# A change to a kernel

A Trainium2 kernel in raw Bass. Each change is traced through the code before it is run; then its result is given, and at the end why.

## The inputs

From the reference program:

~~~python
kernel_name = 'mk_adj_preln_d4_adj_512_2d96b9'
~~~

The reference program's inputs, by name, type and shape:

~~~text
x: float32 [3327, 512]
adj: int32 [3327, 3327]
L0_gnn_W_self: float32 [512, 512]
L0_gnn_b_self: float32 [512]
L0_gnn_W_nb: float32 [512, 512]
L0_gnn_b_nb: float32 [512]
L0_gnn_W_comb: float32 [1024, 512]
L0_gnn_b_comb: float32 [512]
L1_gnn_W: float32 [8, 512, 64]
L1_gnn_a: float32 [8, 128]
L2_gnn_W: float32 [4, 128, 128]
L2_gnn_a: float32 [4, 256]
L3_gnn_W: float32 [512, 512]
L3_gnn_a1: float32 [512]
L3_gnn_a2: float32 [512]
~~~

## The kernel

This version passes the check below. Parts that the changes do not touch are left out, as marked.

~~~python
import concourse.bass as bass
from concourse import mybir
from contextlib import ExitStack
N, D, P = 3327, 512, 128
NT = 26
NEG = -9000000000000000.0
HEADS = [1, 8, 4, 1]
FP32 = mybir.dt.float32
I32 = mybir.dt.int32
ALU = mybir.AluOpType
ACT = mybir.ActivationFunctionType
AX = mybir.AxisListType
class Turns:
    def __init__(self, nc, ctx, name):
        self.sems = {(e, n): ctx.enter_context(nc.semaphore(f"{name}_{e}{n}")) for e in ENGINES for n in (1, 16)}
        self.items = []
        self.last = None
    def turn(self, engine, fn, amount=1):
        item = {"engine": engine, "fn": fn, "amount": amount, "wait": None, "to": None}
        if self.last is not None:
            n = self.last["amount"]
            self.last["to"] = item["wait"] = self.sems[engine, n]
        self.items.append(item)
        self.last = item
    def dma(self, fn):
        self.turn("sync", fn, 16)
    def loop(self, count, body):
# ... lines 28 to 36 left out
        after = {"engine": "sync", "fn": None, "amount": 1, "wait": None, "to": None}
# ... lines 38 to 49 left out
                e.wait_ge(item["wait"], 16 if item["wait"] is self.sems[name, 16] else 1)
                e.sem_clear(item["wait"])
# ... lines 52 to 57 left out
ENGINES = ["sync", "tensor", "vector", "scalar", "gpsimd"]
def rsqrt_steps(y, var, hv, t, wide=False):
    guess = float(0x5F3759DF - (1 << 30) - (1 << 22))
    yield lambda e: e.tensor_scalar(hv, var, 1e-5, -0.5, ALU.add, ALU.mult)
    yield lambda e: e.tensor_scalar(y.bitcast(I32), hv.bitcast(I32), -0.5, guess, ALU.mult, ALU.add)
    for _ in range(3):
        if wide:
            yield lambda e: e.tensor_tensor(t, y, y, ALU.mult)
            yield lambda e: e.tensor_tensor(t, t, hv, ALU.mult)
            yield lambda e: e.scalar_tensor_tensor(y, t, 1.5, y, ALU.add, ALU.mult)
        else:
            yield lambda e: e.tensor_scalar(t, hv, y, y, ALU.mult, ALU.mult)
            yield lambda e: e.tensor_scalar(y, t, 1.5, y, ALU.add, ALU.mult)
def chain_dense(T, nc, g, dr):
    f = g["f"]
    ident, ps, ps2, ps3 = g["ident"], g["ps"], g["ps2"], g["ps3"]
    WE = g["WE"]
    hT = f(0, 4 * N).rearrange("p (k n) -> p k n", n=N)
    WH = f(13312, 26 * D).rearrange("p (t o) -> p t o", o=D)
    base = 13312 * 2
    DB, U = f(base, N), f(base + 3328, N)
    ADJ = f(base + 6656, N).bitcast(I32)
    V = f(base + 9984, N)
    PT = f(base + 13312, NT * P).rearrange("p (t i) -> p t i", i=P)
# ... lines 82 to 85 left out
    XT, YT, VT, H, HT, BI = (f(b2 + D * k, D) for k in range(6))
    W = f(b2 + 3328, 4 * D).rearrange("p (k o) -> p k o", k=4)
    W2 = f(b2 + 3328 + 4 * D, 4 * D).rearrange("p (k o) -> p k o", k=4)
    st = g["small"]
    WDB = f(x0, 4 * P).rearrange("p (k i) -> p k i", i=P)
    def at(e, i):
        return bass.ds(nc.s_assert_within(i * P - ((i + 7) >> 5), 0, N - P, skip_runtime_bounds_check_because="i < 26"), P)
# ... lines 93 to 108 left out
    for l in range(4):
        NH, F = HEADS[l], D // HEADS[l]
        T.dma(lambda e, i, l=l: e.dma_start(W.rearrange("p k o -> p (k o)"), dr["PW"][0 if l == 0 else l + 1]))
# ... lines 112 to 124 left out
            def tr(e, i):
                for k in range(4):
                    last = e.transpose(ps[:, k * P:(k + 1) * P], H[:, k * P:(k + 1) * P], ident)
                return last
# ... lines 129 to 132 left out
            def product(w, n, to):
                def mm(e, i):
                    for k in range(4):
                        last = e.matmul(ps[:, 0:n], HT[:, k * P:(k + 1) * P], w(k), start=k == 0, stop=k == 3)
                    return last
                T.turn("tensor", mm)
# ... lines 139 to 160 left out
                    def db(e, i, j=j, n=n):
                        for k in range(4):
                            last = e.matmul(ps[:, 0:n], WDB[:, k, :], hT[:, k, j:j + n], start=k == 0, stop=k == 3)
                        return last
# ... lines 165 to 189 left out
                    def tr(e, i, js=js, c=c):
                        for j, n in js:
                            last = e.transpose(ps[0:n, (j - c) * P:(j - c + 1) * P], U[:, j * P:j * P + n], ident)
                        return last
# ... lines 194 to 200 left out
                def mm(e, i):
                    for j in range(NT):
                        n = min(P, N - j * P)
                        last = e.matmul(ps2[:, 0:F], PT[0:n, j, :], WH[0:n, j, h * F:(h + 1) * F],
                                        start=j == 0, stop=j == NT - 1)
                    return last
# ... lines 207 to 212 left out
FP16 = mybir.dt.float16
U8 = mybir.dt.uint8
U32 = mybir.dt.uint32
NC = 5
NK = 16
SEG = 416
NSEG = 8
HALF = 256
ROW = 2 * HALF + 8
WIDE = 2 * HALF + 16
FAR = 4096.0
class Queues:
    def __init__(self, nc, ctx):
        self.nc, self.ctx = nc, ctx
        self.sem = {e: ctx.enter_context(nc.semaphore(f"q_{e}")) for e in ENGINES[1:]}
        self.count = dict.fromkeys(self.sem, 0)
        self.slots = {}
        self.marks = {}
        self.items = {e: [] for e in ENGINES}
    def op(self, engine, fn, key=None):
        if key is not None:
            self.count[engine] += 1
            assert key not in self.marks, key
            self.marks[key] = (self.sem[engine], self.count[engine])
        self.items[engine].append((fn, self.sem[engine] if key is not None else None, 1))
    def dma(self, engine, fn, slot, key):
        if slot not in self.slots:
            self.slots[slot] = [self.ctx.enter_context(self.nc.semaphore(f"d_{slot}")), 0]
        s = self.slots[slot]
        s[1] += 16
        self.marks[key] = (s[0], s[1])
        self.items[engine].append((fn, s[0], 16))
    def wait(self, engine, *keys):
        for key in keys:
            self.items[engine].append((None, key, 0))
    def emit(self, e, name):
        met = {}
        for fn, x, n in self.items[name]:
            if fn is None:
                sem, value = self.marks[x]
                if met.get(id(sem), 0) < value:
                    met[id(sem)] = value
                    e.wait_ge(sem, value)
            else:
                last = fn(e)
                if x is not None:
                    last.then_inc(x, n)
class Thread:
    def __init__(self, a=0.0, b=1.0):
        self.a, self.b = a, b
        self.ops = []
    def __call__(self, fn, *after, key=None, dep=True):
        self.ops.append((fn, after, key, dep))
def merged(Q, *threads):
    threads = [t for t in threads if t.ops]
    at = sorted((t.a + (t.b - t.a) * (n + 0.5) / len(t.ops), k, n) for k, t in enumerate(threads) for n in range(len(t.ops)))
    if Q.count["vector"]:
        Q.wait("vector", merged.last)
    last = {}
    for _, k, n in at:
        fn, after, key, dep = threads[k].ops[n]
        if dep and n:
            Q.wait("vector", last[k])
        Q.wait("vector", *after)
        last[k] = ("v", Q.count["vector"])
        Q.op("vector", fn, last[k])
        if key is not None:
            Q.marks[key] = Q.marks[last[k]]
        merged.last = last[k]
def sparse(Q, nc, g, dr):
    f, psum = g["f"], g["psum"]
    ident, WE = g["ident"], g["WE"]
    V, S, T, G, SP = "vector", "scalar", "tensor", "gpsimd", "sync"
    HALFROW = NSEG * SEG // 2
    NG = 4
    at = [0]
    def take(n, shape=None, dt=None):
        v = f(at[0], n)
        at[0] += n
        if dt is not None:
            v = v.bitcast(dt)
        return v if shape is None else v.rearrange(shape[0], **shape[1])
    X = take(NT * D, ("p (t o) -> p t o", dict(o=D)))
    SbW, STbW = take(NT * 160), take(NT * 160)
    Sb, STb = (v.bitcast(U8).rearrange("p (t e) -> p t e", t=NT) for v in (SbW, STbW))
    K1 = take(NT * 20, ("p (t c k) -> p t c k", dict(c=NC, k=NK)), U8)
    WLF = [take(4 * WIDE) for _ in range(2)]
    W0 = [w[:, 0:4 * D].rearrange("p (k o) -> p k o", k=4) for w in WLF]
    WL = [w.rearrange("p (k a o) -> p k a o", k=4, a=2) for w in WLF]
    IDX = take(NT * 6, ("p (t c) -> p t c", dict(c=6)), U32)
    SM = take(2 * NT * 16, ("p (a t h) -> p a t h", dict(a=2, h=16)))
    R = take(NT * 18, ("p (t c) -> p t c", dict(c=18)))
    NEGM = take(NT * NK, ("p (t k) -> p t k", dict(k=NK)))
    DEG, END, FL, RDEG, HS = take(NT), take(NT), take(NT), take(NT), take(4 * NT, ("p (k t) -> p k t", dict(k=4)))
    UPPER = take(P)
    I128, K16, EC, ROWID = take(P), take(NK), take(NC), take(1)
    hsum, mrow = take(4), take(ROW)
    small = [take(20) for _ in range(2)]
    fl = take(4)
    H = take(D)
    HT = [take(D, ("p (k i) -> p k i", dict(k=4))) for _ in range(2)]
    WO = [take(WIDE) for _ in range(2)]
    shared = at[0]
    ADJ = [take(N + 1) for _ in range(2)]
    S1, S2 = (take(4 * D, ("p (k o) -> p k o", dict(k=4))) for _ in range(2))
    PA, PB = (v[:, NT * 160 - 4 * D:].rearrange("p (k o) -> p k o", k=4) for v in (SbW, STbW))
    FREE = (NT * 160 - 4 * D) // 160
    AB = WO[1][:, 0:D]
    IO = take(HALFROW // 2, None, FP16)
    MARK = [take(HALFROW, None, FP16) for _ in range(2)]
    CAND, CAND2 = take(64), take(64)
    VO = take(D)
    tmp16 = take(NK)
    kk, colf, z5 = take(NC), take(NC), take(NC)
    tmp80 = take(NC * NK, ("p (c k) -> p c k", dict(c=NC)))
    E640, A640, STF = take(640), take(320, None, FP16), take(640)
    ST6, MV = take(NT * 6, ("p (t c) -> p t c", dict(c=6))), take(NT * 2, ("p (t c) -> p t c", dict(c=2)))
    RS, NM, HV, TT = take(NT), take(NT), take(NT), take(NT)
    assert at[0] <= g["arena_words"], at[0]
    at[0] = shared
    GB = [take(NC * WIDE, ("p (c o) -> p c o", dict(c=NC))) for _ in range(NG)]
    ST32 = take(640)
    SEL = [g["sel"][:, k, :] for k in range(3)] + [take(640)]
    DK = take(NC * NK * 8)
    EM = take(NK * 8)
    U5 = take(NC * 8, ("p (c h) -> p c h", dict(c=NC)))
    Y = take(D)
    VT = [take(D) for _ in range(2)]
    Y2 = VT[0]
    rden, u8 = take(8), take(8)
    assert at[0] <= g["arena_words"], at[0]
    p_q, p_ell, p_t, p_small = psum[:, 0, 0:80], psum[:, 0, 128:256], psum[:, 1, :], psum[:, 4, :]
    p_prep, p_bias = [psum[:, 5, :], psum[:, 6, :]], psum[:, 7, :]
    p_list, p_own = psum[:, 0, 0:NC * 18], [psum[:, 2, :], psum[:, 3, :]]
    p_num = [psum[:, 2:4, :], psum[:, 4:6, :]]
    p_wh = psum[:, 6:8, 0:HALF + 8]
    def rows(t):
        return min(P, N - t * P)
    def parts(t):
        return [(0, P)] if t < NT - 1 else [(0, 112), (112, rows(t))]
    def pool(fn, key, *after):
        if pool.last:
            Q.wait(G, pool.last)
        Q.wait(G, *after)
        Q.op(G, fn, key)
        pool.last = key
    pool.last = None
    def iota(out, pattern, base, mult, key):
        pool(lambda e: e.iota(out, pattern=pattern, base=base, channel_multiplier=mult,
                              allow_small_or_imprecise_dtypes=True), key)
    def pieces(engine, dst, src, t, slot, key):
        keys = []
        for q, (a, b) in enumerate(parts(t)):
            Q.dma(engine, lambda e, a=a, b=b: e.dma_start(dst(a, b), src(a, b)), f"{slot}_{q}", (*key, q))
            keys.append((*key, q))
        return keys
    def done(key, t):
        return [(*key, q) for q in range(len(parts(t)))]
    def load_adj(t):
        if t >= 2:
            Q.wait(SP, ("mark", t - 2))
        if t == NT - 1:
            Q.wait(SP, "adjpad")
        buf = ADJ[t % 2].bitcast(I32)
        pieces(SP, lambda a, b: buf[a:b, 0:N], lambda a, b: dr["adj"][t * P + a:t * P + b, :], t, f"adj{t % 2}", ("adj", t))
    def weights(l, key):
        slot, which = (l + 1) % 2, l + 1
        Q.wait(SP, ("pwout", which), *([("pwout", 0), ("pwout", 1)] if l < 3 else []))
        src = dr["PW"][which].rearrange("p (k a o) -> p k a o", k=4, a=2)
        for a in range(2):
            Q.dma(SP, lambda e, a=a: e.dma_start(WL[slot][:, :, a, 0:HALF], src[:, :, a, :]), f"wl{slot}{a}", (*key, a))
    def natural(x):
        return x.rearrange("(k p) o -> p k o", p=P)
    def prep_load(fn, slot, key, *after, engine=G):
        Q.wait(engine, *after)
        Q.dma(engine, fn, slot, key)
    def prep_loads(which):
        w, b = (("W_nb", "b_nb"), ("W_self", "b_self"))[which]
        half = D * (1 - which)
        engine = G if which else SP
        prep_load(lambda e: e.dma_start(PA, natural(dr[w])), f"pa{which}", ("pal", which), *([("ptr", 0, 3)] if which else []), engine=engine)
        prep_load(lambda e: e.dma_start(PB, natural(dr["W_comb"][half:half + D, :])), f"pb{which}", ("pbl", which),
                  *([("pbias", 0)] if which else []), engine=engine)
        prep_load(lambda e: e.dma_start(g["bcol"], dr[b].rearrange("(k p) -> p k", p=P), allow_slow_non_contiguous=True),
                  f"pbc{which}", ("pbc", which), *([("pbias", 0)] if which else []), engine=engine)
# ... lines 398 to 416 left out
    pool(lambda e: e.memset(WEall, 0.0), "we0")
    Q.dma(SP, lambda e: e.dma_start(g["brow"][0:1, 1, :], dr["b_comb"].rearrange("(a n) -> a n", a=1)), "bcomb", "bcomb")
    load_adj(0)
    prep_loads(0)
    load_adj(1)
    Q.dma(SP, lambda e: e.dma_start(X[:, 0:13, :], dr["x"][0:13 * P, :].rearrange("(t p) o -> p t o", p=P)), "xa", "xa")
    Q.wait(SP, "mrow0")
    Q.dma(SP, lambda e: e.dma_start(dr["T"][0][N:N + 1, :], mrow[0:1, 0:D]), "zero", "zero")
    def late_loads():
        Q.dma(SP, lambda e: e.dma_start(X[:, 13:25, :], dr["x"][13 * P:25 * P, :].rearrange("(t p) o -> p t o", p=P)), "xb", "xb")
        Q.wait(SP, "xpad")
        pieces(SP, lambda a, b: X[a:b, NT - 1, :], lambda a, b: dr["x"][(NT - 1) * P + a:(NT - 1) * P + b, :], NT - 1, "xc", ("xc",))
    def first_norm(t0, t1, key, *after):
        v = Thread()
        for t in range(t0, t1):
            v(lambda e, t=t: e.bn_stats(ST6[:, t, :], X[:, t, :]), *(after if t == t0 else []), dep=False)
        for t in range(t0, t1):
            v(lambda e, t=t: e.bn_aggr(MV[:, t, :], ST6[:, t, :]), dep=t == t0)
        for fn in rsqrt_steps(RS[:, t0:t1], MV[:, t0:t1, 1], HV[:, t0:t1], TT[:, t0:t1], True):
            v(fn)
        v(lambda e: e.scalar_tensor_tensor(NM[:, t0:t1], MV[:, t0:t1, 0], -1.0, RS[:, t0:t1], ALU.mult, ALU.mult), key=key)
        return v
    def prep_bank(key, fn, after, out):
        bank = p_prep[len(prep_bank.keys) % 2]
        if len(prep_bank.keys) >= 2:
            Q.wait(T, prep_bank.keys[-2])
        Q.wait(T, *after)
        for c in range(4):
            Q.op(T, lambda e, c=c: fn(e, bank, c), key if c == 3 else None)
        Q.wait(S, key, *out[2])
        Q.op(S, lambda e: e.activation(out[1], bank, ACT.Copy), out[0])
        prep_bank.keys.append(out[0])
    prep_bank.keys = []
    def prep_transposed(name, src, dst, loaded, free):
        for k in range(4):
            prep_bank(("ptr", name, k),
                      lambda e, bank, c, k=k: e.transpose(bank[:, c * P:(c + 1) * P], src[:, c, k * P:(k + 1) * P], ident),
                      [loaded, "ident"], (("pc", name, k), dst[:, k, :], free))
    def prep_product(which, k):
        prep_bank(("pm", which, k),
                  lambda e, bank, c: e.matmul(bank, S1[:, c, k * P:(k + 1) * P], PB[:, c, :], start=c == 0, stop=c == 3),
                  [("pc", which, 3), ("pbl", which)], (("pw", which, k), W0[which][:, k, :], []))
        if k == 3:
            Q.marks["w", 10 * which] = Q.marks["pw", which, 3]
    def prep_bias(which):
        Q.wait(T, ("pbc", which), ("pbl", which))
        for c in range(4):
            Q.op(T, lambda e, c=c: e.matmul(p_bias[0:1, :], g["bcol"][:, c:c + 1], PB[:, c, :], start=which == 0 and c == 0,
                                            stop=False), ("pbias", which) if c == 3 else None)
        if which:
            Q.wait(T, "bcomb", "ones")
            Q.op(T, lambda e: e.matmul(p_bias[0:1, :], g["ones"][0:1, 0:1], g["brow"][0:1, 1, :], start=False, stop=True), "pbsum")
            Q.wait(S, "pbsum")
            Q.op(S, lambda e: e.activation(g["brow"][0:1, 0, :], p_bias[0:1, :], ACT.Copy), "bias")
    def prep_out(which):
        src = W0[which] if which < 2 else S1
        prep_load(lambda e: e.dma_start(dr["PW"][which], src.rearrange("p k o -> p (k o)")), f"pw{which}", ("pwout", which),
                  *([("pw", which, 3)] if which < 2 else []))
    def prep_scores(l, s, *ready):
        NH, F = HEADS[l], D // HEADS[l]
        if l < 3:
            src = dr[f"a{l}"][:, s * F:(s + 1) * F].rearrange("(q h) o -> q h o", q=1)
        else:
            src = dr[f"a3{s}"].rearrange("(q h o) -> q h o", q=1, h=1)
        prep_load(lambda e: e.dma_start(AB.rearrange("p (h o) -> p h o", h=NH), src.broadcast_to([P, NH, F])), "ab", ("ab", l, s))
        pool(lambda e: e.tensor_tensor(S2, S1, AB.unsqueeze(1).broadcast_to([P, 4, D]), ALU.mult), ("pmul", l, s),
             ("ab", l, s), *ready)
    def prep_reduce(l, s):
        v = Thread()
        NH, F = HEADS[l], D // HEADS[l]
        v(lambda e: e.tensor_reduce(WE[:, l - 1, :, 8 - 8 * s:8 - 8 * s + NH], S2.rearrange("p k (h o) -> p k h o", o=F), AX.X, ALU.add),
          ("pmul", l, s), "we0", key=("pred", l, s))
        return v
    def prep_later():
        prep_out(0)
        prep_out(1)
        Q.wait(G, "bias")
        Q.dma(G, lambda e: e.dma_start(dr["PB"], g["brow"][0:1, 0, :]), "pbout", "pbout")
        for h in range(8):
            prep_load(lambda e, h=h: e.dma_start(S1[:, :, h * 64:(h + 1) * 64], natural(dr["W1"][h])), f"s1_{h}", ("s1", h),
                      ("pm", 1, 3))
        prep_scores(1, 0, *[("s1", h) for h in range(8)], ("pm", 1, 3))
        prep_out(2)
        Q.wait(G, ("pmul", 1, 0))
        prep_scores(1, 1, ("pred", 1, 0))
        raw = S2[:, 0, :].rearrange("p (h o) -> p h o", h=4)
        prep_load(lambda e: e.dma_start(raw, dr["W2"].rearrange("h p o -> p h o")), "w2", "w2", ("pred", 1, 1))
        parts4 = [[(0, 1), (1, -1), (2, -1), (3, -1)], [(1, 1), (0, 1), (3, -1), (2, 1)],
                  [(2, 1), (3, 1), (0, 1), (1, -1)], [(3, 1), (2, -1), (1, 1), (0, 1)]]
        for q in range(4):
            for b in range(4):
                c, sign = parts4[q][b]
                dst = S1[:, b, :].rearrange("p (h q o) -> p h q o", h=4, q=4)[:, :, q, :]
                pool(lambda e, dst=dst, c=c, sign=sign: e.tensor_scalar(dst, raw[:, :, c * 32:(c + 1) * 32], float(sign), None, ALU.mult),
                     ("ham", q, b), "w2", ("pwout", 2))
        Q.wait(G, ("ham", 3, 3))
        prep_out(3)
        prep_scores(2, 0)
        Q.wait(G, ("pmul", 2, 0))
        prep_scores(2, 1, ("pred", 2, 0))
        prep_load(lambda e: e.dma_start(S2, natural(dr["W3"])), "w3", "w3", ("pred", 2, 1))
        prep_scores(3, 0, ("pc", 3, 3))
        prep_out(4)
        Q.wait(G, ("pmul", 3, 0))
        prep_scores(3, 1, ("pred", 3, 0))
    def node_h(t, m, scale, bias, *after):
        n = rows(t)
        Q.wait(S, *after)
        if m:
            Q.wait(S, ("tr", m - 1))
        Q.op(S, lambda e: e.activation(H[0:n, :], X[0:n, t, :], ACT.Relu, bias=bias[0:n, :], scale=scale[0:n, :]), ("h", m))
    def node_tr(t, m):
        n = rows(t)
        Q.wait(T, ("h", m))
        if m:
            Q.wait(T, ("ht", m - 1))
        for k in range(4):
            Q.op(T, lambda e, k=k: e.transpose(p_t[:, k * P:k * P + n], H[0:n, k * P:(k + 1) * P], ident[0:n, 0:n]),
                 ("tr", m) if k == 3 else None)
    def node_ht(t, m, sums):
# ... lines 537 to 545 left out
        else:
            Q.op(S, lambda e: e.activation(ht[:, :, 0:n], p_t.rearrange("p (k i) -> p k i", k=4)[:, :, 0:n], ACT.Copy),
                 ("ht", m))
    def mark(t):
        Q.wait(S, *done(("adj", t), t), ("mark0", t % 2))
        if t >= 2:
            Q.wait(S, ("scan", t - 2))
        Q.op(S, lambda e: e.activation(MARK[t % 2][:, 0:N], ADJ[t % 2].bitcast(I32)[:, 0:N], ACT.Sign), ("mark", t))
    def scan(t):
        v = Thread()
        mk = MARK[t % 2]
        v(lambda e: e.tensor_tensor(mk.rearrange("p (a n) -> p a n", a=2), mk.rearrange("p (a n) -> p a n", a=2),
                                    IO.unsqueeze(1).broadcast_to([P, 2, HALFROW]), ALU.mult), ("mark", t), "io")
        for s in range(NSEG):
            v(lambda e, s=s: e.max(CAND[:, s * 8:s * 8 + 8], mk[:, s * SEG:(s + 1) * SEG]), dep=s == 0,
              key=("scan", t) if s == NSEG - 1 else None)
        r = R[:, t, :]
        v(lambda e: e.tensor_scalar(CAND2[:, 32:64], CAND[:, 32:64], 0.0, float(HALFROW), ALU.is_gt, ALU.mult))
        v(lambda e: e.tensor_reduce(FL[:, t:t + 1], CAND.rearrange("p (s k) -> p s k", k=8)[:, :, 7], AX.X, ALU.max), dep=False)
        v(lambda e: e.tensor_tensor(CAND[:, 32:64], CAND[:, 32:64], CAND2[:, 32:64], ALU.add))
        v(lambda e: e.max(r[:, 0:8], CAND))
        v(lambda e: e.match_replace(CAND2, r[:, 0:8], CAND, 0.0))
        v(lambda e: e.max(r[:, 8:16], CAND2))
        v(lambda e: e.tensor_scalar(tmp16, r[:, 0:16], 0.0, 0.0, ALU.is_gt, ALU.add, accum_out=DEG[:, t:t + 1]))
        v(lambda e: e.tensor_scalar(tmp16[:, 0:1], DEG[:, t:t + 1], 0.0, float(N + 1), ALU.is_equal, ALU.mult))
        v(lambda e: e.tensor_scalar(DEG[:, t:t + 1], DEG[:, t:t + 1], 1.0, None, ALU.max), key=("deg", t))
        v(lambda e: e.tensor_tensor(r[:, 0:1], r[:, 0:1], tmp16[:, 0:1], ALU.add), dep=False)
        v(lambda e: e.tensor_copy(r[:, 17:18], ROWID), "rowid", dep=False)
        v(lambda e: e.tensor_scalar(NEGM[:, t, :], K16, DEG[:, t:t + 1], -1e30, ALU.is_ge, ALU.mult), "k16",
          key=("r", t))
        return v
    def off(t):
        Q.wait(T, ("deg", t), "upper")
        if t:
            Q.wait(T, ("end", t - 1))
        Q.op(T, lambda e: e.matmul(p_small[:, 0:1], UPPER, DEG[:, t:t + 1], start=True, stop=True), ("off", t))
    def spread(t):
        v = Thread(0.3, 0.8)
        r = R[:, t, :]
        v(lambda e: e.tensor_copy(r[:, 16:17], p_small[:, 0:1]), ("off", t), ("r", t))
        v(lambda e: e.tensor_tensor(END[:, t:t + 1], DEG[:, t:t + 1], p_small[:, 0:1], ALU.add), key=("end", t), dep=False)
        v(lambda e: e.tensor_scalar(A640, E640, r[:, 16:17], None, ALU.is_ge), "e640")
        v(lambda e: e.scalar_tensor_tensor(STF, E640, END[:, t:t + 1], A640, ALU.is_lt, ALU.mult),
          *([("stb", t - 1), ("edges", t - 1)] if t else []), key=("stf", t))
        return v
    def lists(t):
        v = Thread(0.25, 1.0)
        pe = p_list.rearrange("p (c k) -> p c k", k=18)
        v(lambda e: e.tensor_tensor(kk, EC, pe[:, :, 16], ALU.subtract), ("edges", t), "ec")
        v(lambda e: e.tensor_tensor(K1[:, t, :, :], K16.unsqueeze(1).broadcast_to([P, NC, NK]),
                                    kk.unsqueeze(2).broadcast_to([P, NC, NK]), ALU.is_equal))
        v(lambda e: e.tensor_tensor(Sb[:, t, :].rearrange("p (c i) -> p c i", c=NC), I128.unsqueeze(1).broadcast_to([P, NC, P]),
                                    pe[:, :, 17:18].broadcast_to([P, NC, P]), ALU.is_equal), "i128",
          *([("pm", 1, 3), ("pbias", 1)] if t >= FREE else []), dep=False)
        v(lambda e: e.tensor_tensor(tmp80, K1[:, t, :, :], pe[:, :, 0:NK], ALU.mult), key=("sb", t))
        v(lambda e: e.tensor_reduce(colf, tmp80, AX.X, ALU.add))
        v(lambda e: e.tensor_scalar(z5, colf, 0.0, FAR, ALU.is_equal, ALU.mult))
        v(lambda e: e.scalar_tensor_tensor(IDX[:, t, 0:NC], colf, -1.0, z5, ALU.add, ALU.add), key=("idx", t))
        return v
    def edges(t):
        Q.wait(T, ("stf", t))
        if t:
            Q.wait(T, ("sb", t - 1))
        for c in range(NC):
            Q.op(T, lambda e, c=c: e.matmul(p_list[:, c * 18:(c + 1) * 18], STF[:, c * P:(c + 1) * P], R[:, t, :], start=True, stop=True),
                 ("edges", t) if c == NC - 1 else None)
    def stb(t):
        Q.wait(S, ("stf", t), *([("pm", 1, 3), ("pbias", 1)] if t >= FREE else []))
        Q.op(S, lambda e: e.activation(STb[:, t, :], STF, ACT.Copy), ("stb", t))
    def own(t, which, part):
        n = rows(t)
        key = ("pa", "pb")[which]
        dst = p_own[which]
        if part == 0:
            Q.wait(T, ("ht", t), ("w", 10 * which), "bias", "ones")
            if t:
                Q.wait(T, (("wo", "vo")[which], t - 1))
        for k in (2 * part, 2 * part + 1):
            last = k == 3 and which == 0
# ... lines 625 to 629 left out
    def own_out(t, which):
        n = rows(t)
        buf = VO if which else WO[0]
        dst = p_own[which]
        name = ("tout", "vout")[which]
        Q.wait(S, (("pa", "pb")[which], t))
        if t:
            Q.wait(S, *done((name, 0, t - 1), t - 1))
        Q.op(S, lambda e: e.activation(buf[0:n, 0:D], dst[0:n, :], ACT.Copy), (("wo", "vo")[which], t))
        Q.wait(SP, (("wo", "vo")[which], t))
        to = dr["V"] if which else dr["T"][0]
        pieces(SP, lambda a, b: to[t * P + a:t * P + b, :], lambda a, b: buf[a:b, 0:D], t, name, (name, 0, t))
    def first_h(t):
        node_h(t, t, RS[:, t:t + 1], NM[:, t:t + 1], "ln0a" if t < 13 else "ln0b")
    def unit(t, which, part):
        if t == 0 and which == part == 0:
            first_h(0)
            node_tr(0, 0)
            node_ht(0, 0, False)
        own(t, which, part)
        if part:
            own_out(t, which)
        if t + 1 < NT:
            if (which, part) == (0, 0):
                first_h(t + 1)
            if (which, part) == (0, 1):
                node_tr(t + 1, t + 1)
            if (which, part) == (1, 0):
                node_ht(t + 1, t + 1, False)
# ... lines 659 to 665 left out
    prep_loads(1)
    prep_later()
    reduces = {7: (1, 0), 9: (1, 1), 12: (2, 0), 14: (2, 1), 18: (3, 0), 20: (3, 1)}
    mark(0)
    spent = 0.0
    for t in range(NT + 2):
        mine = []
        while work and spent + work[0][0] <= total * (t + 1) / NT + 0.01:
            spent += work[0][0]
            mine.append(work.pop(0)[1])
# ... lines 676 to 688 left out
        if t == 16:
            prep_transposed(3, S2, S1, "w3", [("pwout", 3), ("pmul", 2, 1)])
        merged(Q, *([scan(t)] if t < NT else []), *([spread(t - 1)] if 0 <= t - 1 < NT else []),
               *([lists(t - 2)] if 0 <= t - 2 < NT else []),
               *([first_norm(0, 13, "ln0a", "xa")] if t == 2 else []),
               *([first_norm(13, NT, "ln0b", "xb", "xpad", *done(("xc",), NT - 1))] if t == 6 else []),
               *([prep_reduce(*reduces[t])] if t in reduces else []))
        if t + 2 < NT:
            load_adj(t + 2)
        if t == 0:
            late_loads()
    end = Thread()
    end(lambda e: e.tensor_reduce(fl[:, 0:1], FL, AX.X, ALU.max), ("idx", NT - 1))
    end(lambda e: e.tensor_reduce(fl[:, 1:2], R[:, :, 15], AX.X, ALU.max), dep=False)
    end(lambda e: e.tensor_reduce(fl[:, 2:3], END, AX.X, ALU.max), dep=False)
    end(lambda e: e.reciprocal(RDEG, DEG), dep=False)
    end(lambda e: e.tensor_scalar(fl[:, 2:3], fl[:, 2:3], float(NC * P), None, ALU.is_gt))
    end(lambda e: e.tensor_reduce(fl[:, 3:4], fl[:, 0:3], AX.X, ALU.max), key="fl")
    Q.wait(T, "fl", ("end", NT - 1))
    Q.op(T, lambda e: e.matmul(p_small[:, 0:1], g["ones"], fl[:, 3:4], start=True, stop=True), "flag0")
    end(lambda e: e.tensor_scalar(g["flag"], p_small[:, 0:1], 0.5, None, ALU.is_gt), "flag0", key="flag")
    merged(Q, end)
    for s in range(NG):
        pool(lambda e, s=s: e.memset(GB[s].rearrange("p c o -> p (c o)"), 0.0), ("g0", s), "flag", ("stb", NT - 1),
             ("vo", NT - 1), *done(("vout", 0, NT - 1), NT - 1))
    pool(lambda e: e.memset(VT[(NT - 1) % 2][96:P, :], 0.0), "vpad")
    def layer(l):
        NH, F = HEADS[l], D // HEADS[l]
        width = ROW if l else D
        par = l % 2
        if l < 3:
            Q.wait(SP, ("mean", l - 1) if l >= 1 else ("proj", NT - 1), ("proj", NT - 1))
            weights(l + 1, ("w", l + 1))
            Q.wait(S, ("mean", l - 1) if l >= 1 else ("proj", NT - 1), ("proj", NT - 1))
# ... lines 723 to 725 left out
        def gather(t):
            i, s = l * NT + t, t % NG
            if t == 0:
                Q.wait(G, *[k for u in range(NT) for k in done(("tout", l, u), u)], ("meanout", l) if l else "zero",
                       *[("g0", u) for u in range(NG)], ("idx", NT - 1))
            if t >= NG:
                Q.wait(G, ("pg", i - NG))
            elif l:
                Q.wait(G, *[("pg", l * NT - u) for u in range(1, NG + 1)])
            for c in range(NC):
                Q.dma(G, lambda e, c=c: e.indirect_dma_start(
                    GB[s][:, c, 0:width], None, dr["T"][l],
                    bass.IndirectOffsetOnAxis(ap=IDX[:, t, c:c + 1], axis=0), bounds_check=N, oob_is_err=False),
                    f"g{s}{c}", ("g", i, c))
        def sel(t):
            i = l * NT + t
            if i >= 4:
                Q.wait(S, ("num", i - 4))
            if i == 3:
                Q.wait(S, ("g0", 0))
            Q.op(S, lambda e: e.activation(SEL[i % 4], Sb[:, t, :], ACT.Copy), ("sel", i))
        def st32(t):
            i = l * NT + t
            if i == NT:
                Q.wait(S, ("g0", 0))
            if i > NT:
                Q.wait(S, ("sme", i - 1))
            Q.op(S, lambda e: e.activation(ST32, STb[:, t, :], ACT.Copy), ("st32", i))
        def scores(t):
            v = Thread(0.15, 0.2)
            i, s = l * NT + t, t % NG
            d = GB[s][:, :, HALF:HALF + NH]
            dk = DK[:, 0:NC * NK * NH].rearrange("p (c k h) -> p c k h", c=NC, k=NK)
            v(lambda e: e.tensor_tensor(dk, K1[:, t, :, :].unsqueeze(3).broadcast_to([P, NC, NK, NH]),
                                        d.unsqueeze(2).broadcast_to([P, NC, NK, NH]), ALU.mult),
              *[("g", i, c) for c in range(NC)], *([("ell", i - 1)] if i > NT else []), key=("dk", i))
            return v
        def highest(t):
            v = Thread(0.55, 0.95)
            i = l * NT + t
            em = EM[:, 0:NK * NH].rearrange("p (k h) -> p k h", k=NK)
            v(lambda e: e.tensor_tensor(em, p_ell[:, 0:NK * NH].rearrange("p (k h) -> p k h", k=NK),
                                        NEGM[:, t, :].unsqueeze(2).broadcast_to([P, NK, NH]), ALU.add), ("ell", i), key=("em", i))
            v(lambda e: e.tensor_reduce(u8[:, 0:NH], EM[:, 0:NK * NH].rearrange("p (k h) -> p h k", k=NK), AX.X, ALU.max))
            sm = SM[:, par, t, :]
            v(lambda e: e.tensor_tensor(u8[:, 0:NH], u8[:, 0:NH], sm[:, 0:NH], ALU.add), ("sm", l, t), "sm0")
            v(lambda e: e.scalar_tensor_tensor(sm[:, 8:8 + NH], u8[:, 0:NH], 0.2, u8[:, 0:NH], ALU.mult, ALU.max), key=("m8", i))
            return v
        def less_highest(t):
            v = Thread(0.35, 0.6)
            i, s = l * NT + t, t % NG
            d = GB[s][:, :, HALF:HALF + NH]
            pq = p_q[:, 0:NC * 16].rearrange("p (c h) -> p c h", h=16)
            v(lambda e: e.tensor_tensor(U5[:, :, 0:NH], d, pq[:, :, 0:NH], ALU.add), ("sme", i), *([("ell", i + 1)] if t + 1 < NT else []),
              *([("exp", i - 1)] if i > NT else []))
            v(lambda e: e.scalar_tensor_tensor(U5[:, :, 0:NH], U5[:, :, 0:NH], 0.2, U5[:, :, 0:NH], ALU.mult, ALU.max))
            v(lambda e: e.tensor_tensor(U5[:, :, 0:NH], U5[:, :, 0:NH], pq[:, :, 8:8 + NH], ALU.subtract))
            v(lambda e: e.tensor_scalar(U5[:, :, 0:NH], U5[:, :, 0:NH], 0.0, None, ALU.min), key=("u5", i))
            return v
        def ell(t, c):
            i = l * NT + t
            if c == 0:
                Q.wait(T, ("dk", i), ("sel", i), *([("em", i - 1)] if i > NT else []))
            Q.op(T, lambda e: e.matmul(p_ell[:, 0:NK * NH], SEL[i % 4][:, c * P:(c + 1) * P],
                                       DK[:, c * NK * NH:(c + 1) * NK * NH],
                                       start=c == 0, stop=c == NC - 1), ("ell", i) if c == NC - 1 else None)
        def to_edges(t, c):
            i = l * NT + t
            if c == 0:
                Q.wait(T, ("m8", i), ("st32", i), *([("u5", i - 1)] if i > NT else []))
            Q.op(T, lambda e: e.matmul(p_q[:, c * 16:(c + 1) * 16], ST32[:, c * P:(c + 1) * P], SM[:, par, t, :],
                                       start=True, stop=True), ("sme", i) if c == NC - 1 else None)
        def exp(t):
            i = l * NT + t
            Q.wait(S, ("u5", i))
            Q.op(S, lambda e: e.activation(GB[t % NG][:, :, HALF:HALF + NH], U5[:, :, 0:NH], ACT.Exp), ("exp", i))
        def weigh(t, c0, c1):
# ... lines 803 to 812 left out
                    def fn(e, both=both, p=p):
                        both = both.rearrange("p a (h o) -> p a h o", o=F)
                        weight = p.rearrange("p (a h) -> p a h", a=2).unsqueeze(3).broadcast_to([P, 2, NH // 2, F])
                        return e.tensor_tensor(both, both, weight, ALU.mult)
                v(fn, ("exp", i), key=("pgc", j), dep=False)
            return v
        def sums(t, c):
            i, s = l * NT + t, t % NG
            j = i * NC + c
            num = p_num[i % 2]
            if c == 0:
                Q.wait(T, ("sel", i), *([("y", i - 2)] if i >= 2 else []))
            Q.wait(T, ("pgc", j) if l else ("g", i, c))
            first, last = c == 0, c == NC - 1
            both = [(num[:, 0, :], GB[s][:, c, 0:D])]
            if l:
                both = [(num[:, 0, 0:HALF + 8], GB[s][:, c, 0:HALF + 8]), (num[:, 1, 0:HALF], GB[s][:, c, HALF + 8:ROW])]
# ... lines 830 to 869 left out
        def finish_out(t):
            i = l * NT + t
            if l == 3:
                out = VT[t % 2]
                Q.wait(SP, ("y", i))
                pieces(SP, lambda a, b: dr["out"][t * P + a:t * P + b, :], lambda a, b: out[a:b, :], t, f"out{t % 2}", ("out", t))
                return
            m = i + NT
            node_h(t, m, small[m % 2][:, 8:9], small[m % 2][:, 9:10], ("ln", m))
        def products(t, k):
            n = rows(t)
            m = (l + 1) * NT + t
            w, ht = WL[l % 2], HT[m % 2]
            if k == 0:
                Q.wait(T, ("ht", m), ("w", l + 1, 0), ("w", l + 1, 1), ("we", l + 1), ("wo", m - 1))
            for a in range(2):
                Q.op(T, lambda e, a=a: e.matmul(p_wh[0:n, a, :], ht[:, k, 0:n], w[:, k, a, :], start=k == 0, stop=k == 3),
                     ("proj", m) if k == 3 and a == 1 else None)
        def products_out(t):
# ... lines 889 to 892 left out
            if t >= 2:
                Q.wait(S, *done(("tout", l + 1, t - 2), t - 2))
            else:
                Q.wait(S, *[k for u in (NT - 2, NT - 1) for k in done(("tout", l, u), u)])
            Q.op(S, lambda e: e.activation(buf.rearrange("p (a o) -> p a o", a=2)[0:n, :, :], p_wh[0:n, :, :], ACT.Copy), ("wo1", m))
            Q.op(S, lambda e: e.activation(SM[0:n, (l + 1) % 2, t, 0:8], p_wh[0:n, 1, HALF:HALF + 8], ACT.Copy), ("wo", m))
            Q.marks["sm", l + 1, t] = Q.marks["wo", m]
            Q.wait(SP, ("wo1", m))
            pieces(SP, lambda a, b: dr["T"][l + 1][t * P + a:t * P + b, :], lambda a, b: buf[a:b, 0:ROW], t, f"to{t % 2}", ("tout", l + 1, t))
        def load_v(t):
            if t >= 2:
                Q.wait(SP, ("y", t - 2))
            else:
                Q.wait(SP, "vpad", *[k for u in range(NT) for k in done(("vout", 0, u), u)])
            pieces(SP, lambda a, b: VT[t % 2][a:b, :], lambda a, b: dr["V"][t * P + a:t * P + b, :], t, f"v{t % 2}", ("vin", t))
        more = l < 3
# ... lines 909 to 951 left out
        if more:
# ... lines 953 to 966 left out
            Q.wait(T, ("mrow", l))
            Q.wait(SP, ("mrow", l))
            Q.dma(SP, lambda e: e.dma_start(dr["T"][l + 1][N:N + 1, :], mrow[0:1, :]), "meanout", ("meanout", l + 1))
    for l in range(4):
        layer(l)
    Q.wait(SP, *[k for t in (NT - 2, NT - 1) for k in done(("out", t), t)], *[("pwout", k) for k in range(5)], "pbout")
_W = {"W_self": "L0_gnn_W_self", "b_self": "L0_gnn_b_self", "W_nb": "L0_gnn_W_nb", "b_nb": "L0_gnn_b_nb",
      "W_comb": "L0_gnn_W_comb", "b_comb": "L0_gnn_b_comb", "W1": "L1_gnn_W", "a1": "L1_gnn_a",
      "W2": "L2_gnn_W", "a2": "L2_gnn_a", "W3": "L3_gnn_W", "a30": "L3_gnn_a1", "a31": "L3_gnn_a2"}
def program(nc, ins, out):
    dr = {k: ins[v] for k, v in _W.items()}
    dr.update(x=ins["x"], adj=ins["adj"], out=out)
    with ExitStack() as ctx:
        def scratch(name, shape):
            return nc.dram_tensor(name, shape, FP32, kind="Internal").ap()
# ... lines 982 to 991 left out
        arena = ctx.enter_context(nc.sbuf_tensor("arena", [P, words], FP32))
        misc = ctx.enter_context(nc.sbuf_tensor("misc", [P, 1536], FP32))
        sel = ctx.enter_context(nc.sbuf_tensor("sel", [P, 3, 640], FP32))
        flag = ctx.enter_context(nc.sbuf_tensor("flag", [P, 1], I32))
        psum = ctx.enter_context(nc.psum_tensor("psum", [P, 8, D], FP32))
        def f(o, n):
            return arena[:, o:o + n]
# ... lines 999 to 1004 left out
        def run(name, emit):
            with nc.Block(name) as block:
                for engine, on in zip(ENGINES, (block.sync, block.tensor, block.vector, block.scalar, block.gpsimd)):
                    on(lambda e, engine=engine: emit(e, engine))
        Q = Queues(nc, ctx)
# ... lines 1010 to 1013 left out
        def fallback(e, name):
            full = e.value_load(g["flag"][0:1, 0:1], min_val=0, max_val=1)
            with e.If(full == 1):
                Dn.emit(e, name)
        run("dense", fallback)
_INS = ["x", "adj", *_W.values()]
def kernel(**inputs):
# ... lines 1021 to 1026 left out
    for name in _INS:
        a = _np.ascontiguousarray(inputs[name])
        arrays[f"in_{name}"] = a
        args[name] = nc.dram_tensor(f"in_{name}", a.shape, _mybir.dt.from_np(a.dtype), kind="ExternalInput").ap()
    out = nc.dram_tensor("out_0", (N, D), _mybir.dt.float32, kind="ExternalOutput").ap()
# ... lines 1032 to 1035 left out
~~~

## The check

Each version is built for the chip and then run in the instruction-level simulator with its race detector on. The run must end, and the outputs must be finite and agree with the reference within bounds. A version can fail by a data race, a semaphore race, a deadlock, NaN or inf, wrong values, a read of memory that it has not written, or a refusal by the build. The simulator fills memory that was never written with NaN and refuses most reads of bytes that still belong to an earlier tile.

## Change 1, to the kernel above

~~~diff
--- before.py
+++ after.py
@@ -220,6 +220,7 @@
 HALF = 256
 ROW = 2 * HALF + 8
 WIDE = 2 * HALF + 16
+MID = 1664.0
 FAR = 4096.0
 class Queues:
     def __init__(self, nc, ctx):
@@ -304,6 +305,7 @@
     R = take(NT * 18, ("p (t c) -> p t c", dict(c=18)))
     NEGM = take(NT * NK, ("p (t k) -> p t k", dict(k=NK)))
     DEG, END, FL, RDEG, HS = take(NT), take(NT), take(NT), take(NT), take(4 * NT, ("p (k t) -> p k t", dict(k=4)))
+    R16 = [take(9, None, FP16) for _ in range(2)]
     UPPER = take(P)
     I128, K16, EC, ROWID = take(P), take(NK), take(NC), take(1)
     hsum, mrow = take(4), take(ROW)
@@ -325,13 +327,14 @@
     tmp16 = take(NK)
     kk, colf, z5 = take(NC), take(NC), take(NC)
     tmp80 = take(NC * NK, ("p (c k) -> p c k", dict(c=NC)))
-    E640, A640, STF = take(640), take(320, None, FP16), take(640)
+    E640, A640, STF = take(640), take(320, None, FP16), take(320, None, FP16)
     ST6, MV = take(NT * 6, ("p (t c) -> p t c", dict(c=6))), take(NT * 2, ("p (t c) -> p t c", dict(c=2)))
     RS, NM, HV, TT = take(NT), take(NT), take(NT), take(NT)
     assert at[0] <= g["arena_words"], at[0]
     at[0] = shared
     GB = [take(NC * WIDE, ("p (c o) -> p c o", dict(c=NC))) for _ in range(NG)]
-    ST32 = take(640)
+    ST16 = take(320, None, BF16)
+    SM3, rest, Q5 = take(24, None, BF16), take(16), take(80, ("p (c h) -> p c h", dict(c=NC)))
     SEL = [g["sel"][:, k, :] for k in range(3)] + [take(640)]
     DK = take(NC * NK * 8)
     EM = take(NK * 8)
@@ -341,7 +344,7 @@
     Y2 = VT[0]
     rden, u8 = take(8), take(8)
     assert at[0] <= g["arena_words"], at[0]
-    p_q, p_ell, p_t, p_small = psum[:, 0, 0:80], psum[:, 0, 128:256], psum[:, 1, :], psum[:, 4, :]
+    p_q, p_ell, p_t, p_small = psum[:, 0, 0:240], psum[:, 0, 256:384], psum[:, 1, :], psum[:, 4, :]
     p_prep, p_bias = [psum[:, 5, :], psum[:, 6, :]], psum[:, 7, :]
     p_list, p_own = psum[:, 0, 0:NC * 18], [psum[:, 2, :], psum[:, 3, :]]
     p_num = [psum[:, 2:4, :], psum[:, 4:6, :]]
@@ -419,13 +422,17 @@
     load_adj(0)
     prep_loads(0)
     load_adj(1)
-    Q.dma(SP, lambda e: e.dma_start(X[:, 0:13, :], dr["x"][0:13 * P, :].rearrange("(t p) o -> p t o", p=P)), "xa", "xa")
+    GROUPS = [(0, 5), (5, 13), (13, NT)]
+    def load_x(k):
+        a, b = GROUPS[k]
+        b = min(b, NT - 1)
+        Q.dma(SP, lambda e: e.dma_start(X[:, a:b, :], dr["x"][a * P:b * P, :].rearrange("(t p) o -> p t o", p=P)), f"x{k}", ("x", k))
+        if k == 2:
+            Q.wait(SP, "xpad")
+            pieces(SP, lambda a, b: X[a:b, NT - 1, :], lambda a, b: dr["x"][(NT - 1) * P + a:(NT - 1) * P + b, :], NT - 1, "xc", ("xc",))
+    load_x(0)
     Q.wait(SP, "mrow0")
     Q.dma(SP, lambda e: e.dma_start(dr["T"][0][N:N + 1, :], mrow[0:1, 0:D]), "zero", "zero")
-    def late_loads():
-        Q.dma(SP, lambda e: e.dma_start(X[:, 13:25, :], dr["x"][13 * P:25 * P, :].rearrange("(t p) o -> p t o", p=P)), "xb", "xb")
-        Q.wait(SP, "xpad")
-        pieces(SP, lambda a, b: X[a:b, NT - 1, :], lambda a, b: dr["x"][(NT - 1) * P + a:(NT - 1) * P + b, :], NT - 1, "xc", ("xc",))
     def first_norm(t0, t1, key, *after):
         v = Thread()
         for t in range(t0, t1):
@@ -570,7 +577,6 @@
         v(lambda e: e.tensor_scalar(tmp16[:, 0:1], DEG[:, t:t + 1], 0.0, float(N + 1), ALU.is_equal, ALU.mult))
         v(lambda e: e.tensor_scalar(DEG[:, t:t + 1], DEG[:, t:t + 1], 1.0, None, ALU.max), key=("deg", t))
         v(lambda e: e.tensor_tensor(r[:, 0:1], r[:, 0:1], tmp16[:, 0:1], ALU.add), dep=False)
-        v(lambda e: e.tensor_copy(r[:, 17:18], ROWID), "rowid", dep=False)
         v(lambda e: e.tensor_scalar(NEGM[:, t, :], K16, DEG[:, t:t + 1], -1e30, ALU.is_ge, ALU.mult), "k16",
           key=("r", t))
         return v
@@ -582,7 +588,11 @@
     def spread(t):
         v = Thread(0.3, 0.8)
         r = R[:, t, :]
-        v(lambda e: e.tensor_copy(r[:, 16:17], p_small[:, 0:1]), ("off", t), ("r", t))
+        r16 = R16[t % 2]
+        v(lambda e: e.tensor_scalar(r16[:, 0:NK], r[:, 0:NK], -MID, None, ALU.add), ("r", t), *([("edges", t - 2)] if t >= 2 else []))
+        v(lambda e: e.tensor_copy(r16[:, 17:18], ROWID), "rowid", dep=False)
+        v(lambda e: e.tensor_copy(r16[:, 16:17], p_small[:, 0:1]), ("off", t), dep=False)
+        v(lambda e: e.tensor_copy(r[:, 16:17], p_small[:, 0:1]), dep=False)
         v(lambda e: e.tensor_tensor(END[:, t:t + 1], DEG[:, t:t + 1], p_small[:, 0:1], ALU.add), key=("end", t), dep=False)
         v(lambda e: e.tensor_scalar(A640, E640, r[:, 16:17], None, ALU.is_ge), "e640")
         v(lambda e: e.scalar_tensor_tensor(STF, E640, END[:, t:t + 1], A640, ALU.is_lt, ALU.mult),
@@ -597,17 +607,17 @@
         v(lambda e: e.tensor_tensor(Sb[:, t, :].rearrange("p (c i) -> p c i", c=NC), I128.unsqueeze(1).broadcast_to([P, NC, P]),
                                     pe[:, :, 17:18].broadcast_to([P, NC, P]), ALU.is_equal), "i128",
           *([("pm", 1, 3), ("pbias", 1)] if t >= FREE else []), dep=False)
+        v(lambda e: e.tensor_scalar(z5, pe[:, :, 17], 0.0, FAR, ALU.is_equal, ALU.mult), dep=False)
         v(lambda e: e.tensor_tensor(tmp80, K1[:, t, :, :], pe[:, :, 0:NK], ALU.mult), key=("sb", t))
         v(lambda e: e.tensor_reduce(colf, tmp80, AX.X, ALU.add))
-        v(lambda e: e.tensor_scalar(z5, colf, 0.0, FAR, ALU.is_equal, ALU.mult))
-        v(lambda e: e.scalar_tensor_tensor(IDX[:, t, 0:NC], colf, -1.0, z5, ALU.add, ALU.add), key=("idx", t))
+        v(lambda e: e.scalar_tensor_tensor(IDX[:, t, 0:NC], colf, MID - 1.0, z5, ALU.add, ALU.add), key=("idx", t))
         return v
     def edges(t):
         Q.wait(T, ("stf", t))
         if t:
             Q.wait(T, ("sb", t - 1))
         for c in range(NC):
-            Q.op(T, lambda e, c=c: e.matmul(p_list[:, c * 18:(c + 1) * 18], STF[:, c * P:(c + 1) * P], R[:, t, :], start=True, stop=True),
+            Q.op(T, lambda e, c=c: e.matmul(p_list[:, c * 18:(c + 1) * 18], STF[:, c * P:(c + 1) * P], R16[t % 2], start=True, stop=True),
                  ("edges", t) if c == NC - 1 else None)
     def stb(t):
         Q.wait(S, ("stf", t), *([("pm", 1, 3), ("pbias", 1)] if t >= FREE else []))
@@ -640,7 +650,7 @@
         to = dr["V"] if which else dr["T"][0]
         pieces(SP, lambda a, b: to[t * P + a:t * P + b, :], lambda a, b: buf[a:b, 0:D], t, name, (name, 0, t))
     def first_h(t):
-        node_h(t, t, RS[:, t:t + 1], NM[:, t:t + 1], "ln0a" if t < 13 else "ln0b")
+        node_h(t, t, RS[:, t:t + 1], NM[:, t:t + 1], ("ln0", [a <= t < b for a, b in GROUPS].index(True)))
     def unit(t, which, part):
         if t == 0 and which == part == 0:
             first_h(0)
@@ -666,6 +676,7 @@
     prep_loads(1)
     prep_later()
     reduces = {7: (1, 0), 9: (1, 1), 12: (2, 0), 14: (2, 1), 18: (3, 0), 20: (3, 1)}
+    norms = {2: 0, 5: 1, 8: 2}
     mark(0)
     spent = 0.0
     for t in range(NT + 2):
@@ -690,13 +701,19 @@
             prep_transposed(3, S2, S1, "w3", [("pwout", 3), ("pmul", 2, 1)])
         merged(Q, *([scan(t)] if t < NT else []), *([spread(t - 1)] if 0 <= t - 1 < NT else []),
                *([lists(t - 2)] if 0 <= t - 2 < NT else []),
-               *([first_norm(0, 13, "ln0a", "xa")] if t == 2 else []),
-               *([first_norm(13, NT, "ln0b", "xb", "xpad", *done(("xc",), NT - 1))] if t == 6 else []),
+               *([first_norm(*GROUPS[norms[t]], ("ln0", norms[t]), ("x", norms[t]),
+                             *(["xpad", *done(("xc",), NT - 1)] if norms[t] == 2 else []))] if t in norms else []),
                *([prep_reduce(*reduces[t])] if t in reduces else []))
         if t + 2 < NT:
             load_adj(t + 2)
-        if t == 0:
-            late_loads()
+        if t in (1, 3):
+            load_x((t + 1) // 2)
+    clear = Thread()
+    for s in range(NG):
+        clear(lambda e, s=s: e.memset(GB[s].rearrange("p c o -> p (c o)"), 0.0), ("idx", NT - 1), ("stb", NT - 1), ("mark", NT - 1),
+              ("vo", NT - 1), *done(("vout", 0, NT - 1), NT - 1), ("pwout", 4), ("pmul", 3, 1), ("pm", 1, 3), key=("g0", s), dep=False)
+    clear(lambda e: e.memset(VT[(NT - 1) % 2][96:P, :], 0.0), key="vpad", dep=False)
+    merged(Q, clear)
     end = Thread()
     end(lambda e: e.tensor_reduce(fl[:, 0:1], FL, AX.X, ALU.max), ("idx", NT - 1))
     end(lambda e: e.tensor_reduce(fl[:, 1:2], R[:, :, 15], AX.X, ALU.max), dep=False)
@@ -708,10 +725,6 @@
     Q.op(T, lambda e: e.matmul(p_small[:, 0:1], g["ones"], fl[:, 3:4], start=True, stop=True), "flag0")
     end(lambda e: e.tensor_scalar(g["flag"], p_small[:, 0:1], 0.5, None, ALU.is_gt), "flag0", key="flag")
     merged(Q, end)
-    for s in range(NG):
-        pool(lambda e, s=s: e.memset(GB[s].rearrange("p c o -> p (c o)"), 0.0), ("g0", s), "flag", ("stb", NT - 1),
-             ("vo", NT - 1), *done(("vout", 0, NT - 1), NT - 1))
-    pool(lambda e: e.memset(VT[(NT - 1) % 2][96:P, :], 0.0), "vpad")
     def layer(l):
         NH, F = HEADS[l], D // HEADS[l]
         width = ROW if l else D
@@ -727,7 +740,9 @@
             i, s = l * NT + t, t % NG
             if t == 0:
                 Q.wait(G, *[k for u in range(NT) for k in done(("tout", l, u), u)], ("meanout", l) if l else "zero",
-                       *[("g0", u) for u in range(NG)], ("idx", NT - 1))
+                       ("idx", NT - 1))
+            if l == 0 and t < NG:
+                Q.wait(G, ("g0", t))
             if t >= NG:
                 Q.wait(G, ("pg", i - NG))
             elif l:
@@ -750,7 +765,7 @@
                 Q.wait(S, ("g0", 0))
             if i > NT:
                 Q.wait(S, ("sme", i - 1))
-            Q.op(S, lambda e: e.activation(ST32, STb[:, t, :], ACT.Copy), ("st32", i))
+            Q.op(S, lambda e: e.activation(ST16, STb[:, t, :], ACT.Copy), ("st32", i))
         def scores(t):
             v = Thread(0.15, 0.2)
             i, s = l * NT + t, t % NG
@@ -769,17 +784,21 @@
             v(lambda e: e.tensor_reduce(u8[:, 0:NH], EM[:, 0:NK * NH].rearrange("p (k h) -> p h k", k=NK), AX.X, ALU.max))
             sm = SM[:, par, t, :]
             v(lambda e: e.tensor_tensor(u8[:, 0:NH], u8[:, 0:NH], sm[:, 0:NH], ALU.add), ("sm", l, t), "sm0")
-            v(lambda e: e.scalar_tensor_tensor(sm[:, 8:8 + NH], u8[:, 0:NH], 0.2, u8[:, 0:NH], ALU.mult, ALU.max), key=("m8", i))
+            v(lambda e: e.scalar_tensor_tensor(sm[:, 8:8 + NH], u8[:, 0:NH], 0.2, u8[:, 0:NH], ALU.mult, ALU.max))
+            v(lambda e: e.tensor_copy(SM3[:, 0:16], sm), *([("sme", i - 1)] if i > NT else []))
+            v(lambda e: e.tensor_tensor(rest, sm, SM3[:, 0:16], ALU.subtract))
+            v(lambda e: e.tensor_copy(SM3[:, 16:32], rest))
+            v(lambda e: e.tensor_tensor(SM3[:, 32:48], rest, SM3[:, 16:32], ALU.subtract), key=("m8", i))
             return v
         def less_highest(t):
             v = Thread(0.35, 0.6)
             i, s = l * NT + t, t % NG
             d = GB[s][:, :, HALF:HALF + NH]
-            pq = p_q[:, 0:NC * 16].rearrange("p (c h) -> p c h", h=16)
-            v(lambda e: e.tensor_tensor(U5[:, :, 0:NH], d, pq[:, :, 0:NH], ALU.add), ("sme", i), *([("ell", i + 1)] if t + 1 < NT else []),
-              *([("exp", i - 1)] if i > NT else []))
+            v(lambda e: e.tensor_reduce(Q5, p_q.rearrange("p (c a h) -> p c h a", c=NC, a=3), AX.X, ALU.add), ("sme", i),
+              *([("ell", i + 1)] if t + 1 < NT else []), key=("q5", i))
+            v(lambda e: e.tensor_tensor(U5[:, :, 0:NH], d, Q5[:, :, 0:NH], ALU.add), *([("exp", i - 1)] if i > NT else []))
             v(lambda e: e.scalar_tensor_tensor(U5[:, :, 0:NH], U5[:, :, 0:NH], 0.2, U5[:, :, 0:NH], ALU.mult, ALU.max))
-            v(lambda e: e.tensor_tensor(U5[:, :, 0:NH], U5[:, :, 0:NH], pq[:, :, 8:8 + NH], ALU.subtract))
+            v(lambda e: e.tensor_tensor(U5[:, :, 0:NH], U5[:, :, 0:NH], Q5[:, :, 8:8 + NH], ALU.subtract))
             v(lambda e: e.tensor_scalar(U5[:, :, 0:NH], U5[:, :, 0:NH], 0.0, None, ALU.min), key=("u5", i))
             return v
         def ell(t, c):
@@ -792,8 +811,8 @@
         def to_edges(t, c):
             i = l * NT + t
             if c == 0:
-                Q.wait(T, ("m8", i), ("st32", i), *([("u5", i - 1)] if i > NT else []))
-            Q.op(T, lambda e: e.matmul(p_q[:, c * 16:(c + 1) * 16], ST32[:, c * P:(c + 1) * P], SM[:, par, t, :],
+                Q.wait(T, ("m8", i), ("st32", i), *([("q5", i - 1)] if i > NT else []))
+            Q.op(T, lambda e: e.matmul(p_q[:, c * 48:(c + 1) * 48], ST16[:, c * P:(c + 1) * P], SM3,
                                        start=True, stop=True), ("sme", i) if c == NC - 1 else None)
         def exp(t):
             i = l * NT + t
@@ -821,7 +840,7 @@
             j = i * NC + c
             num = p_num[i % 2]
             if c == 0:
-                Q.wait(T, ("sel", i), *([("y", i - 2)] if i >= 2 else []))
+                Q.wait(T, ("sel", i), *([("y", i - 2)] if i >= 2 else ["flag"]))
             Q.wait(T, ("pgc", j) if l else ("g", i, c))
             first, last = c == 0, c == NC - 1
             both = [(num[:, 0, :], GB[s][:, c, 0:D])]
~~~

### Trace

1. The diff, hunk by hunk.
   - Constants: `MID = 1664.0` is added beside FP16, U8 and U32.
   - Arena: `R16` is two 9-word FP16 buffers. `STF` shrinks to 320 words of FP16.
   - Overlay: `ST32` becomes `ST16 = take(320, None, BF16)`. `SM3` (24 words, BF16), `rest` (16) and `Q5` (80) are new.
   - PSUM: `p_q` grows to columns 0:240 and `p_ell` moves to 256:384, both in bank 0.
   - x loads: two halves become three `GROUPS`, with semaphores `x0` to `x2` and keys `("x", k)` and `("ln0", k)`.
   - `scan` loses the ROWID copy. `spread` fills `R16`. `lists` takes z5 from column 17 and adds `MID - 1.0`. `edges` multiplies by `R16`.
   - Memsets of GB and VT move from gpsimd to a vector thread `clear`, before `end`.
   - `gather` waits on one `("g0", t)` at a time. `st32` writes `ST16`.
   - `highest` splits `sm` into three BF16 parts. `less_highest` sums them into `Q5`. `to_edges` writes 48 columns per c. `sums` waits on "flag" for i < 2.

2. Constants and R16. Does centring by 1664 keep indices exact in FP16? Columns run 1 to 3327, and a row with no neighbour has 3328, so the centred values lie between -1664 and 1664. Integers below 2048 are exact in FP16. The offset in column 16 is at most 127 rows times 16 = 2032, also exact. An unused slot holds -1664, and K1 picks only the slot whose k equals the edge's rank. The index returns as colf + 1663, which is column - 1. This closes.

3. Empty edges. With STF zero, all of `pe` is zero, so colf = 0 and z5 = 4096, giving 5759. That is above `bounds_check=N`, as in the old scheme. A real edge has column 17 = ROWID. The old Sb comparison with I128 already needed a nonzero ROWID so that empty edges match no row, although the lines that fill ROWID are left out. No finite-value fault is visible.

4. R16 reuse. For t = 0 and 1 nothing was read before. At t = 2 slot 0 is rewritten after `("edges", t - 2)` = edges(0), the last tensor reader. At t = 25 slot 1 waits on edges(23). `edges(t)` waits on stf(t), a later count on the same vector semaphore than the four writes to `r16`. Columns 0:16, 16 and 17 are all written, so nothing unwritten is read.

5. The overlay and its names. ST16 is `take(320, None, BF16)`, and `take` does `v.bitcast(dt)`. Who binds `BF16`? The module's dtype bindings in print are `FP32 = mybir.dt.float32`, `I32 = mybir.dt.int32`, `FP16 = mybir.dt.float16`, `U8` and `U32`. The imports are `bass`, `mybir` and `ExitStack`, with no star import. The constants hunk adds only `MID`, and no other added line assigns `BF16`.

6. Can a left-out line bind it? The gaps fall inside functions: lines 28 to 57 in `loop` and `emit`, lines 82 to 212 in `chain_dense`, later ones inside `sparse` and `layer`, then `program` and `kernel`. A local of `chain_dense` or `program` is not visible in `sparse`. The first gap within `sparse`, lines 398 to 416, comes after `take(320, None, BF16)`, so an assignment there would be too late. Numbering lines from the top places FP16 at 213, directly after the gap in `chain_dense`, and HALF at 220, matching the hunk header. No printed line uses a BF16 name before the change. So evaluating `ST16 = take(320, None, BF16)` raises a NameError while `sparse` is being traced, before any instruction is simulated.

7. Would the operands have been legal otherwise? ST16 and SM3 are both BF16, and STF and R16 are both FP16, so each matmul has matching 16-bit inputs. Five groups of 48 columns make 240, and p_ell ends at 384 of the bank's 512 columns. The Trainium skill's PSUM page bounds a matmul output by one bank, and this satisfies it.

8. Does the moved clear race? GB covers 4 × 5 × 528 = 10560 words: ADJ (6656), S1 (to 8704) and most of S2 (to 10752). The memsets wait on mark 25 for ADJ's scalar reader, `("pwout", 4)` for the DMA from S1, and `("pmul", 3, 1)` for gpsimd. S2's last reduction is on the vector engine, and `merged` waits on `merged.last`. VT[1] overlaps MARK[1], whose vector reader is earlier and whose scalar writer is mark 25. These close.

9. PSUM bank 4: `flag0` and its vector read use p_small, while sums at i = 1 writes bank 4 of p_num[1]. The added "flag" wait for i < 2 orders them. In `less_highest`, `p_q` is read into `Q5` after sme(i) and ell(i+1), and the next `to_edges` waits on q5(i-1). SM3 is rewritten only after sme(i-1). No conflict is found in the printed lines.

10. The three x groups: could a scalar wait on ln0 1 hold a mark that merge 5 needs? The work schedule, lines 659 to 665 and 676 to 688, is left out, so that remains undecided.

11. Weighing: the undefined name in step 6 is met on every schedule, at construction, ahead of any simulator question. The possible stall in step 10 would come much later. The forecast is that building the kernel stops at the `ST16` line, with the name `BF16` unbound.

Verdict before the run: the build refuses it (chance of passing: 12 in 100).

### Result

The version passed the check.

## Why change 1 passed

A near version failed with a data race:

~~~text
PsumBankConflict: PSUM bank conflict (core 0): DVE READ(psum) and the earlier PE WRITE(psum) both use PSUM bank 4, partitions 0-31, and nothing orders them: the earlier instruction is PE instruction #592 and engine DVE is only synchronized with PE instructions through #584.
Prior Instruction I-1225 :  PE Matmult wait:S[d_g12]>=16 out=[dt.float32@psum_set+2048:[[4096, 128], [1, 512]]] in=[dt.float32@arena_set+35608:[[49700, 128], [1, 512]], dt.float32@sel_set+896:[[1920, 128], [1, 128]]] start_tensor_calc=False stop_tensor_calc=False tile_size=(128, 128) tile_position=(0, 0) 
[cut]
~~~

From that version to this one:

~~~diff
--- before.py
+++ after.py
@@ -841,5 +841,5 @@
             num = p_num[i % 2]
             if c == 0:
-                Q.wait(T, ("sel", i), *([("y", i - 2)] if i >= 2 else []))
+                Q.wait(T, ("sel", i), *([("y", i - 2)] if i >= 2 else ["flag"]))
             Q.wait(T, ("pgc", j) if l else ("g", i, c))
             first, last = c == 0, c == NC - 1
~~~

The likeliest break was PSUM bank 4. `p_small` is `psum[:, 4, :]`: "flag0" writes its first column and the vector engine reads it into `g["flag"]`. `p_num[1]` is `psum[:, 4:6, :]`, which `sums` writes at i = 1. Formerly the gpsimd memsets of GB waited on "flag", and the first gather waited on all four `("g0", u)`, so flag preceded every sum. The change moves the memsets into `clear`, merged before `end`, and that order disappears. `else ["flag"]` restores it: the tensor queue waits for flag at i = 0, ahead of i = 1.

The near version has `else []`. Its message names a matmul waiting on `d_g12` (slot 1, c = 2) at psum offset 2048, which is 4 × 512, bank 4. The DVE read is likely the flag `tensor_scalar`. If #584 is flag0 and each c of layer 0 issues one matmul, five for i = 0 and three for i = 1 reach #592.

The deciding rule comes from the message, and the Trainium skill's PSUM page agrees: two engines may not use one bank and quadrant unordered, even at different columns. "flag" is the vector read's own mark, so the wait covers that read.

On a chip. No chip run of this version is shown, and a pass in the simulator leaves that open.

The trace in hindsight. Step 6 went wrong. "The gaps fall inside functions" was assumed. The gap directly before `FP16 = mybir.dt.float16` and the one ending the file can each hold module-level lines, and a global that `sparse` uses need only exist when `sparse` is called. The printed code therefore never showed `BF16` unbound; the pass shows that it is bound. Step 11 forecast a build failure, met "on every schedule", on that basis, although an unprinted binding decides nothing.

Step 9 had the real risk and the right line, "The added "flag" wait for i < 2 orders them", but did not connect the need for it to the moved memsets, whose removed "flag" wait used to give the order. Step 8 listed only the new waits. Its arithmetic recounts correctly: 10560 words for GB, S2 ending at 10752, VT[1] inside MARK[1]. Step 10 stayed open and no failure came from it. Step 4 miscounted: `spread` makes three writes to `r16`, and the fourth, to `r[:, 16:17]`, goes to R; its conclusion holds all the same.

To carry over. When a block that waited on a mark is moved earlier, list what that wait ordered indirectly, here the first sums behind the flag read of PSUM bank 4, and find the line that orders it now. A name whose binding is not printed does not show a build failure while module-level lines are left out.
